# A change to a kernel

A Trainium2 kernel in raw Bass. Each change is traced through the code before it is run; then its result is given, and at the end why.

## The inputs

From the reference program:

~~~python
kernel_name = 'mk_xattn_ffn_d4_seqx_r8_f1ecb8'
~~~

The reference program's inputs, by name, type and shape:

~~~text
x: float32 [16, 64, 512]
ctx_4096: float32 [16, 64, 512]
L0_xattn_Wq: float32 [64, 64]
L0_xattn_bq: float32 [64]
L0_xattn_Wk: float32 [64, 64]
L0_xattn_bk: float32 [64]
L0_xattn_Wv: float32 [64, 64]
L0_xattn_bv: float32 [64]
L0_xattn_Wo: float32 [64, 64]
L0_xattn_bo: float32 [64]
L0_ffn_w_gate: float32 [256, 512]
L0_ffn_s_wgate: float32 [256]
L0_ffn_w_up: float32 [256, 512]
L0_ffn_s_wup: float32 [256]
L0_ffn_w_down: float32 [512, 256]
L0_ffn_s_wdown: float32 [512]
L0_ffn_inv_gate: float32 [512]
L0_ffn_inv_up: float32 [512]
L0_ffn_inv_inter: float32 [256]
L1_xattn_Wq: float32 [512, 4096]
L1_xattn_Wk: float32 [512, 1024]
L1_xattn_Wv: float32 [512, 1024]
L1_xattn_Wo: float32 [4096, 512]
L1_xattn_q_norm_w: float32 [128]
L1_xattn_k_norm_w: float32 [128]
L1_ffn_weight: float32 [512, 512]
L1_ffn_bias: float32 [512]
L2_xattn_Wq: float32 [512, 512]
L2_xattn_Wk: float32 [512, 128]
L2_xattn_Wv: float32 [512, 128]
L2_xattn_Wo: float32 [512, 512]
L2_ffn_A: float32 [64, 16, 512]
L2_ffn_B: float32 [64, 512, 16]
L2_ffn_Wr: float32 [64, 512]
L3_xattn_Wq: float32 [1536, 512]
L3_xattn_Wk: float32 [384, 512]
L3_xattn_Wv: float32 [384, 512]
L3_xattn_Wo: float32 [512, 1536]
L3_ffn_weight_q3: int32 [8192, 32]
L3_ffn_weight_ranges: float16 [8192, 2]
L3_ffn_bias: float16 [512]
~~~

## The kernel

This version passes the check below. Parts that the changes do not touch are left out, as marked.

~~~python
from contextlib import ExitStack
import numpy as np
import concourse.bass as bass
from concourse import mybir
F32 = mybir.dt.float32
F32R = mybir.dt.float32r
BF16 = mybir.dt.bfloat16
F16 = mybir.dt.float16
I32 = mybir.dt.int32
ALU = mybir.AluOpType
ACT = mybir.ActivationFunctionType
AX = mybir.AxisListType.X
ADD, SUB, MUL, MAX, MIN = ALU.add, ALU.subtract, ALU.mult, ALU.max, ALU.min
NT = 8
# ... lines 15 to 18 left out
BIG = 31448
def view(ap, offset, dims):
    return bass.AP(tensor=ap.tensor, offset=ap.offset + offset, ap=[list(ap.ap[0])] + [list(d) for d in dims])
# ... lines 22 to 25 left out
def pipeline(starts, stages, first=()):
    at = {s: i for i, s in enumerate(starts)}
# ... lines 28 to 40 left out
def stage_order():
# ... lines 42 to 83 left out
    f3 = ["f3_stats", "f3_rows", "f3_turn", "f3_mm"]
# ... lines 85 to 92 left out
    for _ in range(3):
        first, second = next(att0), next(att1)
# ... lines 95 to 130 left out
def psum_uses(stage, i):
# ... lines 132 to 175 left out
        return [(0, (3,)), (1, (4,))]
# ... lines 177 to 186 stand in the diff
        return [("p", (6 + i % 2,))]
# ... lines 188 to 194 left out
        self.bank, self.n = bank, n
# ... lines 196 to 204 left out
PSUM = psum_table()
def layer_norms():
    stats, rows = {}, {}
# ... lines 208 to 222 left out
class Gate:
    def __init__(self, e, own):
        self.e, self.own, self.n, self.met = e, own, 0, {}
    def wait_ge(self, sem, value):
        if value > self.met.get(sem.name, 0):
            self.e.wait_ge(sem, value)
            self.met[sem.name] = value
    def mark(self, ins):
        self.n += 1
        ins.then_inc(self.own, 1)
class PoolGate(Gate):
# ... lines 234 to 236 left out
    def to(self, sem):
        self.sent[sem.name] = self.sent.get(sem.name, 0) + 1
        self.last = sem, self.sent[sem.name]
        return sem, 1
class Signals:
    pass
def build_program(nc, d, out):
    ctx = ExitStack()
    with ctx:
        def sb(name, shape, dt=F32):
            return ctx.enter_context(nc.sbuf_tensor(name, shape, dt))
        def sem(name):
            return ctx.enter_context(nc.semaphore(name))
        S = Signals()
        full = [sem(f"bank{b}_full") for b in range(8)]
        free = [sem(f"bank{b}_free") for b in range(8)]
        for use in PSUM.values():
            use.full, use.free = full[use.bank], free[use.bank]
        S.dve, S.act, S.pool = sem("dve_step"), sem("act_step"), sem("pool_step")
        S.mv, S.rstd, S.xn = sem("ln_stats"), sem("ln_rstd"), sem("ln_rows")
        S.zero, S.zp, S.two = sem("dve_constants"), sem("pool_constants"), sem("l0_wo_masked")
        S.cp, S.qx, S.band = sem("l0_windows"), sem("l0_q_masked"), sem("l0_band")
        S.exp0, S.rc0, S.pn0 = sem("l0_exp"), sem("l0_reciprocal"), sem("l0_probs")
        S.mg, S.qs, S.qg, S.qu = sem("f0_smoothed"), sem("f0_step"), sem("f0_q_gate"), sem("f0_q_up")
        S.sg, S.sx, S.it, S.mi, S.qi = (sem("f0_gate"), sem("f0_exp"), sem("f0_inter"), sem("f0_inter_smoothed"),
                                        sem("f0_q_inter"))
        S.x0f, S.cth, S.ctl = sem("f0_x"), sem("ctx_high"), sem("ctx_low")
# ... lines 264 to 270 stand in the diff
        S.kx, S.e2, S.r2, S.p2 = sem("l2_k_masked"), sem("l2_exp"), sem("l2_reciprocal"), sem("l2_probs")
        S.nm, S.g2, S.w3f = sem("f2_max"), sem("f2_exp"), sem("f3_weight")
        D = Signals()
        D.x = [sem(f"d_row{t}") for t in range(NT)]
        D.cn = [sem(f"d_cn{k}") for k in range(2)]
        D.ident, D.nw, D.w0, D.f0, D.ct = sem("d_ident"), sem("d_nw"), sem("d_w0"), sem("d_f0"), sem("d_ct")
        D.wq1, D.wo1, D.kv1, D.w2q, D.mk = sem("d_wq1"), sem("d_wo1"), sem("d_kv1"), sem("d_w2q"), sem("d_masks")
        D.f1, D.x2, D.wb, D.w2o, D.f2, D.x3 = (sem("d_f1"), sem("d_x2"), sem("d_wb"), sem("d_w2o"), sem("d_f2"),
                                               sem("d_x3"))
        D.wo3, D.w3, D.f3, D.out = sem("d_wo3"), sem("d_w3"), sem("d_f3"), sem("d_out")
        banks = [ctx.enter_context(nc.psum_tensor(f"pb{i}", [128, 1024], F32)) for i in range(4)]
        def bank(use):
            return banks[use.bank // 2][:, 512 * (use.bank % 2):512 * (use.bank % 2) + 512]
# ... lines 284 to 296 left out
        CXf = [sb(n, [128, 8192])[:, :] for n in ("CXhf", "CXlf")]
        cT, LT = CXf[1], CXf[0]
        R0 = 0
        R1, RF, RW = R0 + 7224, R0 + 19512, R0 + 28376
        with ExitStack() as places:
            here = [0]
            def at(name, lo, n, dt=F32R):
                if lo > here[0]:
                    places.enter_context(nc.sbuf_tensor(f"before_{name}", [128, lo - here[0]], F32))
                here[0] = lo + n
                return places.enter_context(nc.sbuf_tensor(name, [128, n], dt))[:, :]
            woh, wol = at("woh", R1, 2048), at("wol", R1 + 2048, 2048)
            oh, ol = at("oh", R1 + 4096, 1024), at("ol", R1 + 5120, 1024)
            wqh, wql = at("wqh", R1 + 6144, 2048), at("wql", R1 + 8192, 2048)
            wkh, wkl = at("wkh", R1 + 10240, 1024), at("wkl", R1 + 11264, 1024)
            w2h, w2l = at("w2h", R0 + 27288, 1024), at("w2l", RW + 2048, 1024)
        with ExitStack() as places:
            here = [0]
# ... lines 315 to 322 stand in the diff
            w3fh, w3fl = at("w3fh", R0 + 12384, 2048), at("w3fl", R0 + 14432, 2048)
        big = sb("big", [128, BIG])
        def carve(lo, hi):
            pos = [lo]
# ... lines 327 to 333 left out
        def slots(al, n, size, dt=F32):
# ... lines 335 to 349 left out
        def q2_rows(b, rp):
            lo = (b % 2 * 2 + rp) * 2048 + b // 2 * 256 + 64
# ... lines 352 to 376 left out
        wq1, w1 = al(2048), al(1024)
        wo1 = [big[:, R1 + 2048:R1 + 4096]] + [big[:, RF:RF + 2048]] * 7
# ... lines 379 to 390 left out
        w2q, w2kv = al(2048).rearrange("p (c r n) -> p c r n", c=4, r=4), al(1024)
# ... lines 392 to 408 left out
        al = carve(R0, R0 + 8192)
        K3a, V3 = al(2048), al(6144).rearrange("p (b n) -> p b n", b=16)
        Q3 = carve(R0 + 9784, R0 + 11832)(2048)
# ... lines 412 to 418 stand in the diff
        E3, PT3 = slots(al, 2, 512), slots(al, 2, 512)
        b3h, b3 = al(512, F16), al(512)
        q3 = big[:, R0 + 14432:R0 + 16480].bitcast(I32)
        w3f = q3.bitcast(F32)
# ... lines 423 to 433 stand in the diff
        l2_done = PSUM["l2_c", 7, "p"]
        f2_done = PSUM["f2_o", 7, "p"]
        kv3_done = PSUM["l3_kv", 7, "v15"]
        def project_use(j):
            return PSUM["l1_d", j, "p"] if j < 64 else PSUM["l3_c", j - 64, "p"]
        def cn_place(t):
            return CPt[t % 2], D.cn[t % 2], 16 * (t // 2 + 1)
        def xn_user(kind, t):
            if kind == "l0":
                return PSUM["l0_project", 4 * t, "q"]
# ... lines 444 to 450 stand in the diff
                p = PSUM[kind + "_turn", t, "p"]
                xb = xn[:, XN[kind, t] % 2, :]
                on.wait_ge(S.xn, ROWS[kind, t] + 1)
# ... lines 454 to 629 left out
            def weigh(p, turned, hd, v_of, pt):
                on.wait_ge(turned.free, turned.n + 1)
                on.wait_ge(p.free, p.n)
                for s in range(2):
# ... lines 634 to 647 stand in the diff
                turn_probs(PSUM["l1_t", i, "p"], i, E1[i % 2])
            def l1_v(i):
                on.wait_ge(S.v, i + 1)
                weigh(PSUM["l1_v", i, "p"], PSUM["l1_t", i, "p"], 128, lambda s: v1[i % 4][:, s * 128:s * 128 + 128],
                      PT1[i % 2])
            def l1_d(i):
                n = weight_turn(i)
                if n is not None:
                    on.wait_ge(S.mx4, n + 1)
# ... lines 657 to 663 stand in the diff
            def f1_mm(t):
                p, turned, w = PSUM["f1_mm", t, "p"], PSUM["f1_turn", t, "p"], PSUM["l1_d", 34, "w4"]
# ... lines 666 to 668 left out
                x3 = quarters(xT4[t % 2])
# ... lines 670 to 672 left out
            def l2_kv(k):
                hf, which = divmod(k, 2)
                p = PSUM["l2_kv", k, "p"]
                on.wait_ge(S.w2l, 2)
# ... lines 677 to 783 left out
            def l3_kv(i):
                g = i // 2
                lt_ready("l3", 2 * g)
# ... lines 787 to 799 stand in the diff
                else:
                    on.wait_ge(S.w3kl, 6)
                    for b in range(4 * g, 4 * g + 4):
                        p = PSUM["l3_kv", i, f"v{b}"]
# ... lines 804 to 811 left out
            def l3_q(i):
                h, t = divmod(i, NT)
                if t % 4:
                    return
# ... lines 816 to 840 stand in the diff
                        c0 = (2 * (t % 4) + s) * 256 + k * 128
                        a = pe.matmul(bank(p)[:, (2 * s + k) * 128:(2 * s + k) * 128 + 128], Q3[0:96, c0:c0 + 128],
                                      k3_rows(2 * t + s, h), start=(s + k == 0),
# ... lines 844 to 847 left out
            def l3_v(i):
                h, t = divmod(i, NT)
                for b in (14, 15):
                    v3 = PSUM["l3_kv", 7, f"v{b}"]
                    on.wait_ge(v3.free, v3.n + 1)
# ... lines 853 to 860 stand in the diff
                on.wait_ge(S.f3l, 4)
# ... lines 862 to 869 left out
            do = dict(begin=begin, l0_project=l0_project, l0_scores=l0_scores, l0_turn=l0_turn, l0_weigh=l0_weigh,
# ... lines 871 to 874 left out
                      l3_v=l3_v, l3_c=l3_c, f3_mm=f3_mm)
# ... lines 876 to 880 left out
        def vector_program(v):
# ... lines 882 to 899 left out
            def rows(kind, t):
                n = STATS[kind, t]
                x_ready(kind, t)
                on.wait_ge(S.rstd, n + 1)
                if kind == "f0":
                    dst = xb0
                    on.wait_ge(S.mg, 2 * t)
                else:
                    k = XN[kind, t]
                    dst = xn[:, k % 2, :]
                    if k >= 2 and XN_AT[k - 2][0] == "f1":
                        on.wait_ge(S.mx4, 4 + XN_AT[k - 2][1] + 1)
                    elif k >= 2:
                        user = xn_user(*XN_AT[k - 2])
                        on.wait_ge(user.full, user.n + 1)
                v.tensor_scalar(dst, X[:, t, :], mv[:, n % 4, 0:1], rs[:, n % 4, :], SUB, MUL).then_inc(S.xn, 1)
# ... lines 916 to 924 left out
            def turn(kind, t):
                p, old = PSUM[kind + "_turn", t, "p"], None
                on.wait_ge(S.xh, SPLIT[kind, t] + 1)
                if kind == "l3":
                    old = PSUM["l2_s", 2 * t + 1, 1]
                elif kind == "f3":
                    old = PSUM[lt_user(kind, t)]
# ... lines 932 to 942 stand in the diff
                ex, top = s_[:, 0:16], s_[:, 16:32]
                on.mark(v.tensor_reduce(am, s3, AX, MAX, apply_absolute_value=True))
# ... lines 945 to 967 left out
                v.scalar_tensor_tensor(q4[n % 2].rearrange("p (g n) -> p g n", g=16), bc(top, 32), -1.0, r3_,
                                       MUL, MAX).then_inc(S.mx4, 1)
# ... lines 970 to 1021 left out
            def f0_gate(t):
# ... lines 1023 to 1029 left out
                v.scalar_tensor_tensor(g0, bank(p)[:, 0:256], s_[:, 1:2], sgw, MUL, MUL).then_inc(S.sg, 1)
                v.scalar_tensor_tensor(u0, bank(p)[:, 256:512], s_[:, 4:5], suw, MUL, MUL).then_inc(p.free, 1)
# ... lines 1032 to 1049 left out
            def f0_down(t):
                p, s_ = PSUM["f0_down", t, "p"], s0[t % 6]
                on.wait_ge(p.full, p.n + 1)
                v.scalar_tensor_tensor(xg0, bank(p), s_[:, 7:8], sdw, MUL, MUL).then_inc(p.free, 1)
# ... lines 1054 to 1070 stand in the diff
                on.wait_ge(S.rr, i + 1)
                if i >= 2:
                    turned = PSUM["l1_b", i - 2, "q"]
                    on.wait_ge(turned.full, turned.n + 1)
                v.tensor_tensor(quarters(qn[i % 2]), quarters(bank(p)),
                                bc(rr[i % 2][:, 0:4], 128), MUL).then_inc(p.free, 1)
# ... lines 1077 to 1079 left out
                    on.wait_ge(turned.full, turned.n + 1)
                v.tensor_tensor(kn[i % 2].rearrange("p (g n) -> p g n", g=2),
# ... lines 1082 to 1088 stand in the diff
                p, k = PSUM["l1_b", i, "q"], PSUM["l1_b", i, "k"]
                if i >= 2:
# ... lines 1091 to 1097 left out
                v.tensor_scalar(KT[i % 2], bank(k)[:, 0:256], wk_, None, MUL).then_inc(k.free, 1)
# ... lines 1099 to 1102 left out
                v.tensor_reduce(m[j % 2], quarters(bank(p)), AX, MAX, negate=True).then_inc(S.m, 1)
            def row_reciprocal(p, j, z, r):
# ... lines 1105 to 1128 stand in the diff
            def f1_norm(t):
                rows("f1", t)
# ... lines 1131 to 1136 left out
            def l2_a(b):
# ... lines 1138 to 1144 left out
                v.tensor_tensor(VX[b % 5], bank(p)[:, 0:128], M2, MUL).then_inc(p.free, 1)
# ... lines 1146 to 1203 left out
            def f2_h(t):
# ... lines 1205 to 1208 left out
                for n in range(2):
                    p = PSUM["f2_h", t, n]
                    on.wait_ge(p.full, p.n + 1)
                    v.tensor_tensor(hg[:, n * 512:n * 512 + 512].rearrange("p (g k) -> p g k", g=32),
                                    bank(p).rearrange("p (g k) -> p g k", g=32),
                                    bc(g5[t % 2][:, 32 * n:32 * n + 32], 16), MUL).then_inc(p.free, 1)
# ... lines 1215 to 1248 stand in the diff
                    c = slice(512 * j, 512 * j + 512)
                    v.tensor_tensor(w3fl[:, c], w3f[:, c], w3fh[:, c].bitcast(F32), SUB).then_inc(S.f3l, 1)
# ... lines 1251 to 1272 left out
        def scalar_program(a):
            on = Gate(a, S.act)
            def turn(kind, t):
# ... lines 1276 to 1279 left out
                if (kind, t) in SPLIT:
# ... lines 1281 to 1291 stand in the diff
                    a.dma_start(dst, d[name]).then_inc(D.w0, 16)
# ... lines 1293 to 1296 left out
                a.copy(bandb[0:16], band[0:16]).then_inc(S.band, 1)
            def l0_project(u):
# ... lines 1299 to 1306 left out
                a.copy(VW[u % 4], bank(p)).then_inc(p.free, 1)
            def q_and_k(u, t):
# ... lines 1309 to 1312 left out
                a.activation(qs[t % 2], bank(p), ACT.Identity, bias=bq0, scale=1.0).then_inc(p.free, 1)
# ... lines 1314 to 1346 left out
            def to_steps(x, rr_, n, done):
                on.wait_ge(S.qs, n)
                on.wait_ge(S.zero, 7)
                a.activation(x, x, ACT.Identity, bias=mgp, scale=rr_).then_inc(done, 1)
# ... lines 1351 to 1356 left out
            def ints(p, dst, n):
                on.wait_ge(p.full, p.n + 1)
                on.wait_ge(S.zero, 6)
                a.activation(dst, bank(p)[:, 0:n], ACT.Identity, bias=mg, scale=1.0).then_inc(p.free, 1)
# ... lines 1361 to 1366 left out
            def f0_gate(t):
                on.wait_ge(S.sg, t + 1)
                on.wait_ge(S.it, t)
                a.activation(e0, g0, ACT.Exp, scale=-1.0).then_inc(S.sx, 1)
# ... lines 1371 to 1374 left out
                ints(PSUM["f0_turn2", t, "p"], qiT, 256)
# ... lines 1376 to 1383 stand in the diff
                    if first + j or i >= 2:
# ... lines 1385 to 1390 left out
            def l1_q(i):
                h, t = divmod(i, NT)
                on.wait_ge(S.rr, i - 1)
                if i == 0:
                    read = PSUM["l0_scores", 4 * NT - 1, "S"]
# ... lines 1396 to 1402 stand in the diff
                squares(i, k, 4, 256).then_inc(S.ss, 1)
                if i >= 4:
                    o = PSUM["l1_v", i - 4, "p"]
                    on.wait_ge(o.full, o.n + 1)
# ... lines 1407 to 1417 stand in the diff
                p, k, s = PSUM["l1_b", i, "q"], PSUM["l1_b", i, "k"], PSUM["l1_s", i - 2, "p"]
# ... lines 1419 to 1423 left out
                a.activation(KT[i % 2], bank(k)[:, 0:256], ACT.Copy, scale=wk_).then_inc(k.free, 1)
# ... lines 1425 to 1435 left out
            def turn_probs(p, pt, weighed):
                on.wait_ge(p.full, p.n + 1)
# ... lines 1438 to 1451 stand in the diff
                turn_probs(PSUM["l1_t", i, "p"], PT1[i % 2], PSUM["l1_v", i - 2, "p"] if i >= 2 else None)
# ... lines 1453 to 1459 stand in the diff
            def l1_d(i):
                h, t = divmod(i, NT)
                n = weight_turn(i)
                if n is not None:
                    copy_bf16(PSUM["l1_d", i, "w4"], w4T[:, :, n * 128:n * 128 + 128])
# ... lines 1465 to 1471 stand in the diff
                    on.wait_ge(w.full, w.n + 1)
                copy_bf16(PSUM["f1_turn", t, "p"], quarters(xT4[t % 2]))
            def l2_kv(k):
                hf, which = divmod(k, 2)
                p, read = PSUM["l2_kv", k, "p"], PSUM["l1_k", 8 * NT - 1, "p"]
                on.wait_ge(read.full, read.n + 1)
# ... lines 1478 to 1486 left out
            def l2_q(n):
                for r in range(4):
# ... lines 1489 to 1491 left out
                    rows = q2_rows(4 * n, r // 2)
                    a.copy(view(rows, r % 2 * 64, [[256, 2], [4096, 2], [1, 64]]),
                           bank(p)[:, 0:256].rearrange("p (t b q) -> p t b q", t=2, b=2)).then_inc(p.free, 1)
            def l2_s(b):
                for rp in range(2):
                    p, s_ = PSUM["l2_s", b, rp], sm[(2 * b + rp) % 6]
                    on.wait_ge(p.free, p.n + 1)
                    a.activation(s_, s_, ACT.Exp, scale=0.25).then_inc(S.e2, 1)
# ... lines 1500 to 1508 left out
            def f2_a(t):
# ... lines 1510 to 1513 left out
                a.activation(g5[t % 2], s5[t % 2], ACT.Exp, bias=nm[t % 2][:, 0:1], scale=1.0).then_inc(S.g2, 1)
            def f2_b(t):
# ... lines 1516 to 1518 left out
                for n in range(2):
                    p = PSUM["f2_b", t, n]
                    on.wait_ge(p.full, p.n + 1)
# ... lines 1522 to 1531 stand in the diff
                on.wait_ge(l2_done.full, l2_done.n + 1)
# ... lines 1533 to 1539 stand in the diff
                        y = a.copy(k3_rows(0, h, 4), bank(p)[0:96, :])
                    else:
# ... lines 1542 to 1550 stand in the diff
                    return
                on.wait_ge(f2_done.full, f2_done.n + 1)
# ... lines 1553 to 1579 stand in the diff
                    on.wait_ge(kv3_done.full, kv3_done.n + 1)
                    a.copy(w3fh[:, 512 * j:512 * j + 512], w3f[:, 512 * j:512 * j + 512]).then_inc(S.f3h, 1)
            do = dict(begin=begin, l0_project=l0_project, l0_scores=l0_scores, l0_turn=l0_turn, l0_weigh=l0_weigh,
# ... lines 1583 to 1585 left out
                      l3_a=l3_a, l3_t=l3_t, l3_v=l3_v, l3_c=l3_c)
# ... lines 1587 to 1591 left out
        def pool_program(g):
# ... lines 1593 to 1718 left out
            def l3_c(i):
# ... lines 1720 to 1753 left out
        def sync_program(s):
            on = Gate(s, None)
            def load(dst, src, landed):
                s.dma_start(dst, src).then_inc(landed, 16)
# ... lines 1758 to 1807 left out
            def l1_d(i):
# ... lines 1809 to 1811 left out
                on.wait_ge(S.wol, 4 * (h + 2))
# ... lines 1813 to 1817 left out
            def f1_begin(_):
# ... lines 1819 to 1821 left out
                on.wait_ge(S.wol, 4)
# ... lines 1823 to 1826 left out
            def f2_begin(_):
# ... lines 1828 to 1834 left out
                load(w3kv, d["w3kv"], D.x3)
            def l3_begin(_):
                on.wait_ge(l2_done.full, l2_done.n + 1)
# ... lines 1838 to 1844 stand in the diff
                load(q3, d["q3"], D.f3)
                for c in range(4):
                    for k in range(2):
# ... lines 1848 to 1855 stand in the diff
                    on.wait_ge(S.w3l, 3 * (h + 2))
                    load(w3[h + 2], d["w3"][h + 2][:, 0:1536], D.w3)
# ... lines 1858 to 1865 stand in the diff
                    on.wait_ge(x.free, x.n + 1)
# ... lines 1867 to 1882 left out
def host_layout(i):
# ... lines 1884 to 1911 left out
    def rep(a, dt=np.float32):
        return np.tile(np.asarray(a)[None, :], (128, 1))
    def rows(w, k):
        return c(w.reshape(k, 128, -1).transpose(1, 0, 2))
# ... lines 1916 to 1921 left out
    w1 = np.zeros((8, 128, 5120), np.float32)
# ... lines 1923 to 1936 left out
    g = np.arange(128) // 16
    m["M2"] = (g[None, :] % 2 == (p // 64)[:, None]).astype(np.float32)
    m["km"] = (g[:, None] % 4 == np.arange(4)[None, :]).astype(np.float32)
# ... lines 1940 to 1950 stand in the diff
    for k, n in (("mn", 0), ("mx", 1)):
        m[k] = rows(np.repeat(rg[:, :, n].T, 32, axis=0), 4).reshape(128, 4, 2, 2, 128).transpose(0, 1, 3, 2, 4)
# ... lines 1953 to 1968 left out
~~~

## The check

Each version is built for the chip and then run in the instruction-level simulator with its race detector on. The run must end, and the outputs must be finite and agree with the reference within bounds. A version can fail by a data race, a semaphore race, a deadlock, NaN or inf, wrong values, a read of memory that it has not written, or a refusal by the build. The simulator fills memory that was never written with NaN and refuses most reads of bytes that still belong to an earlier tile. The race detector takes semaphore waits and drains, with what follows from them, as order. Queue order serves between TensorE's matmuls and transposes, except in the row-tile case below; on another engine it does not order a compute instruction's write after an earlier compute instruction's read, whatever the distance. It also counts as data races, when nothing orders them, two engines on one PSUM bank and 32-partition quadrant, reads included; two matmuls from different row tiles of one tiling mode into one bank and quadrant; and two Pool instructions in which different Q7 cores both read or both write the same 16 partitions, the cores being counted from each operand's start partition. A wait on an engine's compute instruction covers its earlier compute instructions. Most reads of SBUF or PSUM bytes last written under another tensor's name are refused, padding included.

## Change 1, to the kernel above

~~~diff
--- before.py
+++ after.py
@@ -177,10 +177,10 @@
     if stage in ("f2_h", "f2_b"):
         return [(0, sh), (1, sh)]
     if stage == "l3_kv":
-        return ([(f"k{h}", (1 + h % 2,)) for h in range(4)] if i % 2 == 0
+        return ([(f"k{c}", (1, 2)) for c in range(3)] if i % 2 == 0
                 else [(f"v{b}", (3 + b % 2,)) for b in range(2 * i - 2, 2 * i + 2)])
     if stage == "l3_q":
-        return [(k, (k % 2,)) for k in range(4)] if i % 4 == 0 else []
+        return [(c, (0, 1)) for c in range(3)] if i % 4 == 0 else []
     if stage in ("l3_a", "l3_t", "l3_v"):
         return [("p", ({"l3_a": 2, "l3_t": 4, "l3_v": 5}[stage],))]
     if stage == "l3_c":
@@ -264,7 +264,8 @@
         S.xh, S.ss, S.v, S.rr = sem("x_high"), sem("l1_squares"), sem("l1_v"), sem("l1_rms")
         S.wkh, S.wkl, S.w2h, S.w2l = sem("w1_high"), sem("w1_low"), sem("w2kv_high"), sem("w2kv_low")
         S.w3h, S.w3l, S.w3kh, S.w3kl = sem("w3_high"), sem("w3_low"), sem("w3kv_high"), sem("w3kv_low")
-        S.f3h, S.f3l = sem("f3_high"), sem("f3_low")
+        S.f3h, S.f3l, S.k3, S.q3 = sem("f3_high"), sem("f3_low"), sem("l3_k_heads"), sem("l3_q_heads")
+        S.wo3h, S.wo3l, S.oh3 = sem("wo3_high"), sem("wo3_low"), sem("l3_out_high")
         S.wqh, S.wql, S.woh, S.wol = sem("wq_high"), sem("wq_low"), sem("wo_high"), sem("wo_low")
         S.m, S.r, S.pn, S.oh = sem("att_max"), sem("att_reciprocal"), sem("att_probs"), sem("att_out_high")
         S.mx4, S.xb = sem("mxfp4"), sem("x_bias")
@@ -315,8 +316,8 @@
             w3h = at("w3h", R0 + 8192, 1536)
             w3kh = at("w3kh", R0 + 12384, 3072)
             w3l = at("w3l", R0 + 16992, 1536)
-            woh3, wol3 = at("woh3", R0 + 20064, 2048), at("wol3", R0 + 22112, 2048)
-            oh3, ol3 = at("oh3", R0 + 24160, 1024), at("ol3", R0 + 25184, 1024)
+            woh3, wol3 = at("woh3", R0 + 20064, 1536), at("wol3", R0 + 22112, 1536)
+            oh3, ol3 = at("oh3", R0 + 24160, 768), at("ol3", R0 + 25184, 768)
             w3kl = at("w3kl", RW, 3072)
         with ExitStack() as places:
             here = [0]
@@ -412,7 +413,7 @@
         rg = carve(R0 + 11832, R0 + 12384)(512)
         w3kv = big[:, RW:RW + 3072]
         w3 = [big[:, R0 + 16992:R0 + 18528]] + [big[:, R0 + 18528:R0 + 20064]] * 3
-        wo3 = [big[:, R0 + 22112:R0 + 24160]] + [big[:, R0 + 26208:R0 + 28256]] * 3
+        wo3 = [big[:, R0 + 22112:R0 + 23648]] + [big[:, R0 + 26208:R0 + 27744]] * 3
         al = carve(R0 + 28256, RW)
         m3, z3, r3 = slots(al, 2, 4), slots(al, 2, 4), slots(al, 2, 4)
         al = carve(RW, BIG)
@@ -423,11 +424,13 @@
         mn, mx = [x.bitcast(F16) for x in CXf]
         def range_rows(part, c):
             return view(part, c * 4096 + 6 * 512, [[512, 2], [384, 2], [1, 128]])
-        def k3_rows(b, h, n=1):
+        def third(c):
+            return slice(32 * c, 32 * c + 32)
+        def k3_rows(b, h, n=1, r=slice(0, 96)):
             g, k = divmod(b, 4)
             if g == 0:
-                return K3a[0:96, h * 512 + k * 128:h * 512 + k * 128 + 128 * n]
-            return view(CXf[k // 2][0:96], h * 2048 + (2 * g - 2 + k % 2) * 256,
+                return K3a[r, h * 512 + k * 128:h * 512 + k * 128 + 128 * n]
+            return view(CXf[k // 2][r], h * 2048 + (2 * g - 2 + k % 2) * 256,
                         ([[256, n]] if n > 1 else []) + [[192, 2], [1, 64]])
         l0_done = PSUM["l0_out", 4 * NT - 1, "o"]
         l1_done = PSUM["l1_d", 8 * NT - 1, "p"]
@@ -444,7 +447,7 @@
             return PSUM[{"l1": "l1_turn", "l2": "l2_turn", "f2": "f2_turn", "l3": "l3_turn", "f3": "f3_turn"}[kind], t, "p"]
         def lt_user(kind, t):
             return {"l1": None, "l2": ("l1_k", 56 + t, "p"), "f2": ("l2_q", t // 2, 3), "l3": ("f2_h", t, 1),
-                    "f3": ("l3_q", 24 + t // 4 * 4, 3)}[kind]
+                    "f3": ("l3_q", 24 + t // 4 * 4, 2)}[kind]
         def tensor_program(pe):
             on = Gate(pe, None)
             def turn(kind, t):
@@ -634,14 +637,15 @@
                     a = pe.matmul(bank(p)[0:hd, s * 256:s * 256 + 256], v_of(s), pt[:, s * 256:s * 256 + 256],
                                   start=(s == 0), stop=True, skip_group_check=True)
                 a.then_inc(p.full, 1)
-            def project(p, o, hd, k, parts):
+            def project(p, o, size, k, parts):
                 on.wait_ge(o.free, o.n + 1)
                 on.wait_ge(p.free, p.n)
                 n = 0
-                for h in range(4):
+                for c in range(size):
                     for x, y in three(*parts):
-                        a = pe.matmul(bank(p), x[0:hd, 512 * k + h * 128:512 * k + h * 128 + 128],
-                                      y[0:hd, 512 * h:512 * h + 512], start=(n == 0), stop=(n == 11))
+                        lo = (size * k + c) * 128
+                        a = pe.matmul(bank(p), x[:, lo:lo + 128], y[:, 512 * c:512 * c + 512], start=(n == 0),
+                                      stop=(n == 3 * size - 1))
                         n += 1
                 a.then_inc(p.full, 1)
             def l1_t(i):
@@ -657,7 +661,7 @@
                     on.wait_ge(S.zero, 1)
                     turn_b(PSUM["l1_d", i, "w4"], q4[n % 2])
                 on.wait_ge(S.wol, 4 * (i // NT) + 4)
-                project(PSUM["l1_d", i, "p"], PSUM["l1_v", i, "p"], 128, i % 2, (oh, ol, woh, wol))
+                project(PSUM["l1_d", i, "p"], PSUM["l1_v", i, "p"], 4, i % 2, (oh, ol, woh, wol))
             def f1_turn(t):
                 on.wait_ge(S.mx4, 4 + t + 1)
                 turn_b(PSUM["f1_turn", t, "p"], q4[t % 2])
@@ -787,13 +791,13 @@
                 lt_ready("l3", 2 * g + 1)
                 if i % 2 == 0:
                     on.wait_ge(S.w3kl, 3)
-                    for h in range(4):
-                        p = PSUM["l3_kv", i, f"k{h}"]
+                    for k in range(3):
+                        p = PSUM["l3_kv", i, f"k{k}"]
                         on.wait_ge(p.free, p.n)
                         n = 0
                         for c in range(4):
                             for x, y in three(CXh, CXl, w3kh, w3kl):
-                                a = pe.matmul(bank(p)[0:96, :], y[:, c * 384 + h * 96:c * 384 + h * 96 + 96],
+                                a = pe.matmul(bank(p), y[:, c * 384 + k * 128:c * 384 + k * 128 + 128],
                                               kv_rows(x, c, 4 * g, 4), start=(n == 0), stop=(n == 11))
                                 n += 1
                         a.then_inc(p.full, 1)
@@ -816,25 +820,23 @@
                 on.wait_ge(S.w3l, 3 * h + 3)
                 for tt in range(t, t + 4):
                     lt_ready("l3", tt)
-                for k in range(4):
+                for k in range(3):
                     p = PSUM["l3_q", i, k]
                     on.wait_ge(p.free, p.n)
                     n = 0
                     for c in range(4):
                         for x, y in three(CXh, CXl, w3h, w3l):
-                            a = pe.matmul(bank(p)[0:96, :], y[:, c * 384 + k * 96:c * 384 + k * 96 + 96],
+                            a = pe.matmul(bank(p), y[:, c * 384 + k * 128:c * 384 + k * 128 + 128],
                                           x_tiles(x, c, t, 4), start=(n == 0), stop=(n == 11))
                             n += 1
                     a.then_inc(p.full, 1)
             def l3_a(i):
                 h, t = divmod(i, NT)
-                p, q, k3 = PSUM["l3_a", i, "p"], PSUM["l3_q", i // 4 * 4, 3], PSUM["l3_kv", 6, "k3"]
-                on.wait_ge(q.free, q.n + 1)
-                q = PSUM["l3_q", i // 4 * 4, 2]
-                on.wait_ge(q.free, q.n + 1)
-                on.wait_ge(k3.free, k3.n + 1)
-                k3 = PSUM["l3_kv", 6, "k2"]
-                on.wait_ge(k3.free, k3.n + 1)
+                p = PSUM["l3_a", i, "p"]
+                for c in (1, 2):
+                    q, k3 = PSUM["l3_q", i // 4 * 4, c], PSUM["l3_kv", 6, f"k{c}"]
+                    on.wait_ge(q.free, q.n + 1)
+                    on.wait_ge(k3.free, k3.n + 1)
                 on.wait_ge(p.free, p.n)
                 for s in range(2):
                     for k in range(2):
@@ -853,8 +855,8 @@
                 weigh(PSUM["l3_v", i, "p"], PSUM["l3_t", i, "p"], 96, lambda s: V3[:, 2 * t + s, h * 96:h * 96 + 96],
                       PT3[i % 2])
             def l3_c(i):
-                on.wait_ge(S.wol, 32 + 4 * (i // NT) + 4)
-                project(PSUM["l3_c", i, "p"], PSUM["l3_v", i, "p"], 96, i % 2, (oh3, ol3, woh3, wol3))
+                on.wait_ge(S.wo3l, 3 * (i // NT) + 3)
+                project(PSUM["l3_c", i, "p"], PSUM["l3_v", i, "p"], 3, i % 2, (oh3, ol3, woh3, wol3))
             def f3_mm(t):
                 p = PSUM["f3_mm", t, "p"]
                 lt_ready("f3", t)
@@ -932,11 +934,11 @@
                 if old is not None:
                     on.wait_ge(old.full, old.n + 1)
                 v.tensor_tensor(x_tile(CXl, t), quarters(bank(p)), x_tile(CXh, t).bitcast(F32), SUB).then_inc(p.free, 1)
-            def low_parts(lo, hi, raw, hd, n, high, low, s, first=0):
-                for j in range(first, n):
+            def low_parts(lo, hi, raw, n, high, low, s):
+                for j in range(n):
                     c = slice(512 * j, 512 * j + 512)
                     on.wait_ge(high, n * s + j + 1)
-                    v.tensor_tensor(lo[0:hd, c], raw[0:hd, c], hi[0:hd, c].bitcast(F32), SUB).then_inc(low, 1)
+                    v.tensor_tensor(lo[:, c], raw[:, c], hi[:, c].bitcast(F32), SUB).then_inc(low, 1)
             def mxfp4(src, n):
                 am, s_ = am4[n % 2], s4[n % 2]
                 s3 = src.rearrange("p (g n) -> p g n", g=16)
@@ -1054,17 +1056,17 @@
             def l1_begin(_):
                 on.wait_ge(D.nw, 32)
                 on.mark(v.scalar_tensor_tensor(wk_, qw, 128 ** -0.5, kw, MUL, MUL))
-                low_parts(wql, wqh, wq1, 128, 4, S.wqh, S.wql, 0)
-                low_parts(wkl, wkh, w1, 128, 2, S.wkh, S.wkl, 0)
+                low_parts(wql, wqh, wq1, 4, S.wqh, S.wql, 0)
+                low_parts(wkl, wkh, w1, 2, S.wkh, S.wkl, 0)
                 marks.wk = on.n
             def l1_k(i):
                 h, t = divmod(i, NT)
                 if t == NT - 1 and h < 7:
-                    low_parts(wql, wqh, wq1, 128, 4, S.wqh, S.wql, h + 1)
+                    low_parts(wql, wqh, wq1, 4, S.wqh, S.wql, h + 1)
                 if i == 3:
-                    low_parts(wol, woh, wo1[0], 128, 4, S.woh, S.wol, 0)
+                    low_parts(wol, woh, wo1[0], 4, S.woh, S.wol, 0)
                 if i == 60:
-                    low_parts(w2l, w2h, w2kv, 128, 2, S.w2h, S.w2l, 0)
+                    low_parts(w2l, w2h, w2kv, 2, S.w2h, S.w2l, 0)
             def l1_n(i):
                 h, t = divmod(i, NT)
                 p, k = PSUM["l1_q", i, "p"], PSUM["l1_k", i, "p"]
@@ -1082,7 +1084,7 @@
                                 bank(k).rearrange("p (g n) -> p g n", g=2)[:, :, 0:128],
                                 bc(rr[i % 2][:, 4:6], 128), MUL).then_inc(k.free, 1)
                 if t == NT - 1 and h < 7:
-                    low_parts(wkl, wkh, w1, 128, 2, S.wkh, S.wkl, h + 1)
+                    low_parts(wkl, wkh, w1, 2, S.wkh, S.wkl, h + 1)
             def l1_b(i):
                 if i >= 7 * NT:
                     return
@@ -1105,24 +1107,22 @@
                 on.wait_ge(p.free, p.n + 1)
                 on.wait_ge(S.pn, j - 1)
                 v.reciprocal(r[j % 2], z[j % 2]).then_inc(S.r, 1)
-            def out_low(p, j, hd, high, low):
-                k = 512 * (j % 2)
-                hi, lo = [x[0:hd, k:k + 512].rearrange("p (h b q) -> p b h q", h=4, b=2) for x in (high, low)]
-                on.wait_ge(S.oh, j + 1)
-                v.tensor_tensor(lo, bank(p)[0:hd].rearrange("p (b h q) -> p b h q", b=2, h=4), hi.bitcast(F32),
-                                SUB).then_inc(p.free, 1)
             def l1_s(i):
                 row_max(PSUM["l1_s", i, "p"], i, PSUM["l1_s", i - 2, "p"] if i >= 2 else None, m1)
             def l1_z(i):
                 row_reciprocal(PSUM["l1_s", i, "p"], i, z1, r1)
             def l1_v(i):
-                out_low(PSUM["l1_v", i, "p"], i, 128, oh, ol)
+                p, k = PSUM["l1_v", i, "p"], 512 * (i % 2)
+                hi, lo = [x[:, k:k + 512].rearrange("p (h b q) -> p b h q", h=4, b=2) for x in (oh, ol)]
+                on.wait_ge(S.oh, i + 1)
+                v.tensor_tensor(lo, bank(p).rearrange("p (b h q) -> p b h q", b=2, h=4), hi.bitcast(F32),
+                                SUB).then_inc(p.free, 1)
             def l1_d(i):
                 h, t = divmod(i, NT)
                 n = weight_quant(i)
                 add_x(t, PSUM["l1_d", i, "p"])
                 if t == NT - 1 and h < 7:
-                    low_parts(wol, woh, wo1[h + 1], 128, 4, S.woh, S.wol, h + 1)
+                    low_parts(wol, woh, wo1[h + 1], 4, S.woh, S.wol, h + 1)
                 if n is not None:
                     on.wait_ge(D.f1, 32)
                     mxfp4(wr4[:, n, :], n)
@@ -1215,34 +1215,78 @@
             def f2_o(t):
                 add_x(t, PSUM["f2_o", t, "p"])
             def l3_begin(_):
-                low_parts(w3kl, w3kh, w3kv, 128, 6, S.w3kh, S.w3kl, 0)
+                low_parts(w3kl, w3kh, w3kv, 6, S.w3kh, S.w3kl, 0)
             def l3_kv(i):
                 if i == 4:
-                    low_parts(w3l, w3h, w3[0], 128, 3, S.w3h, S.w3l, 0)
+                    low_parts(w3l, w3h, w3[0], 3, S.w3h, S.w3l, 0)
+                on.wait_ge(l2_done.full, l2_done.n + 1)
                 if i % 2 == 0:
+                    g = i // 2
+                    if g:
+                        read = PSUM["l3_kv", i - 1, f"v{4 * g - 1}"]
+                        on.wait_ge(read.full, read.n + 1)
+                    for c in range(3):
+                        p = PSUM["l3_kv", i, f"k{c}"]
+                        on.wait_ge(S.k3, 3 * g + c + 1)
+                        on.wait_ge(p.full, p.n + 1)
+                        if g == 0:
+                            y = v.tensor_copy(k3_rows(0, 3, 4, third(c)), bank(p)[96:128, :])
+                        else:
+                            for s in range(2):
+                                y = v.tensor_copy(k3_rows(4 * g + 2 * s, 3, 2, third(c)),
+                                                  bank(p)[96:128, 256 * s:256 * s + 256]
+                                                  .rearrange("p (t w n) -> p t w n", t=2, w=2))
+                        y.then_inc(p.free, 1)
                     return
-                on.wait_ge(l2_done.full, l2_done.n + 1)
                 for b in range(2 * i - 2, 2 * i + 2):
                     p = PSUM["l3_kv", i, f"v{b}"]
                     on.wait_ge(p.full, p.n + 1)
                     v.tensor_copy(V3[:, b, :], bank(p)[:, 0:384]).then_inc(p.free, 1)
             def l3_main(_):
-                low_parts(wol3, woh3, wo3[0], 96, 4, S.woh, S.wol, 8)
+                low_parts(wol3, woh3, wo3[0], 3, S.wo3h, S.wo3l, 0)
             def l3_q(i):
                 h, t = divmod(i, NT)
+                if t % 4:
+                    return
+                if i == 0:
+                    on.wait_ge(f2_done.full, f2_done.n + 1)
+                else:
+                    s = PSUM["l3_a", i - 1, "p"]
+                    on.wait_ge(s.full, s.n + 1)
+                for c in range(3):
+                    p = PSUM["l3_q", i, c]
+                    on.wait_ge(S.q3, 3 * (i // 4) + c + 1)
+                    on.wait_ge(p.full, p.n + 1)
+                    v.tensor_scalar(Q3[third(c)].rearrange("p (b h q) -> p b h q", h=4, q=64)[:, :, 3, :],
+                                    bank(p)[96:128, :].rearrange("p (b q) -> p b q", b=8), 96 ** -0.5, None,
+                                    MUL).then_inc(p.free, 1)
                 if t == 4 and h < 3:
-                    low_parts(w3l, w3h, w3[h + 1], 128, 3, S.w3h, S.w3l, h + 1)
+                    low_parts(w3l, w3h, w3[h + 1], 3, S.w3h, S.w3l, h + 1)
             def l3_a(i):
                 row_max(PSUM["l3_a", i, "p"], 64 + i, PSUM["l3_a", i - 2, "p"] if i >= 2 else None, m3)
             def l3_z(i):
                 row_reciprocal(PSUM["l3_a", i, "p"], 64 + i, z3, r3)
             def l3_v(i):
-                out_low(PSUM["l3_v", i, "p"], 64 + i, 96, oh3, ol3)
+                p, k = PSUM["l3_v", i, "p"], 384 * (i % 2)
+                hi, lo = [x[:, k:k + 384].rearrange("p (h b q) -> p h b q", h=3, b=2) for x in (oh3, ol3)]
+                o = bank(p).rearrange("p (b h q) -> p h b q", b=2, h=4)
+                on.wait_ge(p.full, p.n + 1)
+                if i >= 2:
+                    w = PSUM["l3_c", i - 2, "p"]
+                    on.wait_ge(w.full, w.n + 1)
+                for c in range(3):
+                    on.mark(v.tensor_copy(hi[96:128, c], o[third(c), 3]))
+                on.wait_ge(S.oh3, i + 1)
+                v.tensor_tensor(lo[0:96], o[0:96, 0:3], hi[0:96].bitcast(F32), SUB)
+                on.wait_ge(S.dve, on.n)
+                for c in range(3):
+                    y = v.tensor_tensor(lo[96:128, c], o[third(c), 3], hi[96:128, c].bitcast(F32), SUB)
+                y.then_inc(p.free, 1)
             def l3_c(i):
                 h, t = divmod(i, NT)
                 add_x(t, PSUM["l3_c", i, "p"])
                 if t == NT - 1 and h < 3:
-                    low_parts(wol3, woh3, wo3[h + 1], 96, 4, S.woh, S.wol, 9 + h)
+                    low_parts(wol3, woh3, wo3[h + 1], 3, S.wo3h, S.wo3l, h + 1)
                 if 8 <= i < 16 and i % 2 == 0:
                     j = (i - 8) // 2
                     on.wait_ge(S.f3h, j + 1)
@@ -1281,11 +1325,11 @@
                     a.copy(x_tile(CXh, t), quarters(bank(p))).then_inc(S.xh, 1)
                 else:
                     a.copy(x_tile(LT, t), quarters(bank(p))).then_inc(p.free, 1)
-            def high_parts(hi, raw, hd, n, loaded, n_loaded, high):
+            def high_parts(hi, raw, n, loaded, n_loaded, high):
                 on.wait_ge(loaded, n_loaded)
                 for j in range(n):
                     c = slice(512 * j, 512 * j + 512)
-                    a.copy(hi[0:hd, c], raw[0:hd, c]).then_inc(high, 1)
+                    a.copy(hi[:, c], raw[:, c]).then_inc(high, 1)
             def begin(_):
                 for dst, name in ((wq0, "wq0"), (wk0, "wk0"), (wv0, "wv0"), (wob, "wo0"), (bq0, "bq0"), (bk0, "bk0"),
                                   (bo0, "bo0"), (bv0, "bv0"), (hm, "hm"), (hmo, "hmo"), (pad, "pad"), (band[0:16], "band")):
@@ -1376,8 +1420,8 @@
             def l1_begin(_):
                 read = PSUM["l0_scores", 4 * NT - 1, "S"]
                 on.wait_ge(read.full, read.n + 1)
-                high_parts(wqh, wq1, 128, 4, D.wq1, 16, S.wqh)
-                high_parts(wkh, w1, 128, 2, D.kv1, 16, S.wkh)
+                high_parts(wqh, wq1, 4, D.wq1, 16, S.wqh)
+                high_parts(wkh, w1, 2, D.kv1, 16, S.wkh)
             def squares(i, p, first, width):
                 on.wait_ge(p.full, p.n + 1)
                 for j in range(4 if first == 0 else 2):
@@ -1396,7 +1440,7 @@
                     on.wait_ge(read.full, read.n + 1)
                 squares(i, PSUM["l1_q", i, "p"], 0, 128)
                 if t == NT - 1 and h < 7:
-                    high_parts(wqh, wq1, 128, 4, D.wq1, 16 * (h + 2), S.wqh)
+                    high_parts(wqh, wq1, 4, D.wq1, 16 * (h + 2), S.wqh)
             def l1_k(i):
                 h, t = divmod(i, NT)
                 k = PSUM["l1_k", i, "p"]
@@ -1407,11 +1451,11 @@
                 a.copy(v1[i % 4].rearrange("p (s n) -> p s n", s=2),
                        bank(k).rearrange("p (s n) -> p s n", s=2)[:, :, 128:256]).then_inc(S.v, 1)
                 if t == NT - 1 and h < 7:
-                    high_parts(wkh, w1, 128, 2, D.kv1, 16 * (h + 2), S.wkh)
+                    high_parts(wkh, w1, 2, D.kv1, 16 * (h + 2), S.wkh)
                 if i == 3:
-                    high_parts(woh, wo1[0], 128, 4, D.wo1, 16, S.woh)
+                    high_parts(woh, wo1[0], 4, D.wo1, 16, S.woh)
                 if i == 60:
-                    high_parts(w2h, w2kv, 128, 2, D.x2, 16, S.w2h)
+                    high_parts(w2h, w2kv, 2, D.x2, 16, S.w2h)
             def l1_b(i):
                 if i < 7 * NT:
                     return
@@ -1438,14 +1482,6 @@
                 if weighed is not None:
                     on.wait_ge(weighed.full, weighed.n + 1)
                 a.copy(pt, bank(p)).then_inc(p.free, 1)
-            def out_high(p, j, hd, high):
-                k = 512 * (j % 2)
-                if j >= 2:
-                    w = project_use(j - 2)
-                    on.wait_ge(w.full, w.n + 1)
-                on.wait_ge(p.full, p.n + 1)
-                a.copy(high[0:hd, k:k + 512].rearrange("p (h b q) -> p b h q", h=4, b=2),
-                       bank(p)[0:hd].rearrange("p (b h q) -> p b h q", b=2, h=4)).then_inc(S.oh, 1)
             def l1_s(i):
                 exps(PSUM["l1_s", i, "p"], i, m1, E1[i % 2], z1, PSUM["l1_t", i - 2, "p"] if i >= 2 else None)
             def l1_t(i):
@@ -1453,7 +1489,13 @@
             def l1_v(i):
                 if i == 0:
                     on.wait_ge(l0_done.full, l0_done.n + 1)
-                out_high(PSUM["l1_v", i, "p"], i, 128, oh)
+                p, k = PSUM["l1_v", i, "p"], 512 * (i % 2)
+                if i >= 2:
+                    w = PSUM["l1_d", i - 2, "p"]
+                    on.wait_ge(w.full, w.n + 1)
+                on.wait_ge(p.full, p.n + 1)
+                a.copy(oh[:, k:k + 512].rearrange("p (h b q) -> p b h q", h=4, b=2),
+                       bank(p).rearrange("p (b h q) -> p b h q", b=2, h=4)).then_inc(S.oh, 1)
             def copy_bf16(p, dst):
                 on.wait_ge(p.full, p.n + 1)
                 a.copy(dst, quarters(bank(p).bitcast(BF16)[:, 0:512])).then_inc(p.free, 1)
@@ -1465,7 +1507,7 @@
                 if t == NT - 1 and h < 7:
                     w = PSUM["l1_d", i, "p"]
                     on.wait_ge(w.full, w.n + 1)
-                    high_parts(woh, wo1[h + 1], 128, 4, D.wo1, 16 * (h + 2), S.woh)
+                    high_parts(woh, wo1[h + 1], 4, D.wo1, 16 * (h + 2), S.woh)
             def f1_turn(t):
                 if t >= 2:
                     w = PSUM["f1_mm", t - 2, "p"]
@@ -1522,10 +1564,10 @@
                     a.copy(hT[:, n * 512:n * 512 + 512], bank(p)).then_inc(p.free, 1)
             def l3_begin(_):
                 on.wait_ge(l2_done.full, l2_done.n + 1)
-                high_parts(w3kh, w3kv, 128, 6, D.x3, 16, S.w3kh)
+                high_parts(w3kh, w3kv, 6, D.x3, 16, S.w3kh)
             def l3_kv(i):
                 if i == 4:
-                    high_parts(w3h, w3[0], 128, 3, D.w3, 16, S.w3h)
+                    high_parts(w3h, w3[0], 3, D.w3, 16, S.w3h)
                 if i % 2:
                     return
                 g = i // 2
@@ -1533,7 +1575,7 @@
                 if g:
                     read = PSUM["l3_kv", i - 1, f"v{4 * g - 1}"]
                     on.wait_ge(read.full, read.n + 1)
-                for h in range(4):
+                for h in range(3):
                     p = PSUM["l3_kv", i, f"k{h}"]
                     on.wait_ge(p.full, p.n + 1)
                     if g == 0:
@@ -1542,9 +1584,9 @@
                         for s in range(2):
                             y = a.copy(k3_rows(4 * g + 2 * s, h, 2), bank(p)[0:96, 256 * s:256 * s + 256]
                                        .rearrange("p (t w n) -> p t w n", t=2, w=2))
-                    y.then_inc(p.free, 1)
+                    y.then_inc(S.k3, 1)
             def l3_main(_):
-                high_parts(woh3, wo3[0], 96, 4, D.wo3, 16, S.woh)
+                high_parts(woh3, wo3[0], 3, D.wo3, 16, S.wo3h)
             def l3_q(i):
                 h, t = divmod(i, NT)
                 if t % 4:
@@ -1553,27 +1595,33 @@
                 if i:
                     s = PSUM["l3_a", i - 1, "p"]
                     on.wait_ge(s.full, s.n + 1)
-                for k in range(4):
+                for k in range(3):
                     p = PSUM["l3_q", i, k]
                     on.wait_ge(p.full, p.n + 1)
                     a.activation(Q3[0:96].rearrange("p (b h q) -> p b h q", h=4, q=64)[:, :, k, :],
                                  bank(p)[0:96, :].rearrange("p (b q) -> p b q", b=8), ACT.Copy,
-                                 scale=96 ** -0.5).then_inc(p.free, 1)
+                                 scale=96 ** -0.5).then_inc(S.q3, 1)
                 if t == 4 and h < 3:
-                    high_parts(w3h, w3[h + 1], 128, 3, D.w3, 16 * (h + 2), S.w3h)
+                    high_parts(w3h, w3[h + 1], 3, D.w3, 16 * (h + 2), S.w3h)
             def l3_a(i):
                 on.wait_ge(kv3_done.full, kv3_done.n + 1)
                 exps(PSUM["l3_a", i, "p"], 64 + i, m3, E3[i % 2], z3, PSUM["l3_t", i - 2, "p"] if i >= 2 else None)
             def l3_t(i):
                 turn_probs(PSUM["l3_t", i, "p"], PT3[i % 2], PSUM["l3_v", i - 2, "p"] if i >= 2 else None)
             def l3_v(i):
-                out_high(PSUM["l3_v", i, "p"], 64 + i, 96, oh3)
+                p, k = PSUM["l3_v", i, "p"], 384 * (i % 2)
+                if i >= 2:
+                    w = PSUM["l3_c", i - 2, "p"]
+                    on.wait_ge(w.full, w.n + 1)
+                on.wait_ge(p.full, p.n + 1)
+                a.copy(oh3[0:96, k:k + 384].rearrange("p (h b q) -> p h b q", h=3, b=2),
+                       bank(p)[0:96].rearrange("p (b h q) -> p h b q", b=2, h=4)[:, 0:3]).then_inc(S.oh3, 1)
             def l3_c(i):
                 h, t = divmod(i, NT)
                 if t == NT - 1 and h < 3:
                     w = PSUM["l3_c", i, "p"]
                     on.wait_ge(w.full, w.n + 1)
-                    high_parts(woh3, wo3[h + 1], 96, 4, D.wo3, 16 * (h + 2), S.woh)
+                    high_parts(woh3, wo3[h + 1], 3, D.wo3, 16 * (h + 2), S.wo3h)
                 if 8 <= i < 16 and i % 2 == 0:
                     j = (i - 8) // 2
                     on.wait_ge(S.w3f, j + 1)
@@ -1838,7 +1886,7 @@
                 load(w3[0], d["w3"][0][:, 0:1536], D.w3)
             def l3_main(_):
                 on.wait_ge(f2_done.full, f2_done.n + 1)
-                load(wo3[0], d["w3"][0][:, 1536:3584], D.wo3)
+                load(wo3[0], d["w3"][0][:, 1536:3072], D.wo3)
                 on.wait_ge(S.w3l, 3)
                 load(w3[1], d["w3"][1][:, 0:1536], D.w3)
                 on.wait_ge(kv3_done.full, kv3_done.n + 1)
@@ -1848,8 +1896,8 @@
                         load(range_rows(mn, c)[:, :, k, :], d["mn"][:, c, k], D.f3)
                         load(range_rows(mx, c)[:, :, k, :], d["mx"][:, c, k], D.f3)
                 load(b3h, d["b3"], D.f3)
-                on.wait_ge(S.wol, 36)
-                load(wo3[1], d["w3"][1][:, 1536:3584], D.wo3)
+                on.wait_ge(S.wo3l, 3)
+                load(wo3[1], d["w3"][1][:, 1536:3072], D.wo3)
             def l3_q(i):
                 h, t = divmod(i, NT)
                 if t == 4 and h < 2:
@@ -1858,8 +1906,8 @@
             def l3_c(i):
                 h, t = divmod(i, NT)
                 if t == NT - 1 and h < 2:
-                    on.wait_ge(S.wol, 32 + 4 * (h + 2))
-                    load(wo3[h + 2], d["w3"][h + 2][:, 1536:3584], D.wo3)
+                    on.wait_ge(S.wo3l, 3 * (h + 2))
+                    load(wo3[h + 2], d["w3"][h + 2][:, 1536:3072], D.wo3)
             def end(_):
                 for t in range(NT):
                     x = PSUM["f3_mm", t, "p"]
@@ -1940,11 +1988,13 @@
     m["wr"] = rows(i["L2_ffn_Wr"].T, 4)
     m["wa"] = rows(i["L2_ffn_A"].reshape(1024, 512).T, 4)
     m["wb"] = rows(i["L2_ffn_B"].transpose(0, 2, 1).reshape(1024, 512), 8)
-    m["w3kv"] = np.concatenate([rows(i[f"L3_xattn_W{n}"].T, 4).reshape(128, 1536) for n in "kv"], 1)
-    w3 = np.zeros((4, 128, 3584), np.float32)
+    packed = np.concatenate([np.r_[96 * k:96 * k + 96, 288 + 32 * k:320 + 32 * k] for k in range(3)])
+    m["w3kv"] = np.concatenate([rows(i["L3_xattn_Wk"][packed].T, 4).reshape(128, 1536),
+                                rows(i["L3_xattn_Wv"].T, 4).reshape(128, 1536)], 1)
+    w3 = np.zeros((4, 128, 3072), np.float32)
     for h in range(4):
-        w3[h, :, :1536] = rows(i["L3_xattn_Wq"][h * 384:h * 384 + 384].T, 4).reshape(128, 1536)
-        w3[h, :96, 1536:] = i["L3_xattn_Wo"][:, h * 384:h * 384 + 384].T.reshape(4, 96, 512).transpose(1, 0, 2).reshape(96, 2048)
+        w3[h, :, :1536] = rows(i["L3_xattn_Wq"][h * 384 + packed].T, 4).reshape(128, 1536)
+        w3[h, :, 1536:] = rows(i["L3_xattn_Wo"][:, h * 384 + packed].T, 3).reshape(128, 1536)
     m["w3"] = w3
     m["q3"] = rows(i["L3_ffn_weight_q3"].reshape(512, 512).T, 4).reshape(128, 2048)
     rg = i["L3_ffn_weight_ranges"].reshape(512, 16, 2)
~~~

### Trace

1. The diff in order.
- `psum_uses`: `l3_kv` even goes from four uses k0..k3 to three on banks (1, 2); `l3_q` goes from four to three on (0, 1).
- New semaphores: S.k3, S.q3, S.wo3h, S.wo3l, S.oh3.
- `woh3`/`wol3` shrink to 1536 columns, `oh3`/`ol3` to 768, and the raw `wo3` slices to 1536.
- `third(c)` is new and `k3_rows` gains a partition slice. `lt_user` for f3 uses key 2.
- `project` takes a chunk count. PE `l3_kv`/`l3_q` make 128-row outputs, and `l3_a`/`l3_c` waits change.
- `low_parts`/`high_parts` lose `hd` (and `first` in `low_parts`).
- Vector: `out_low` is inlined in `l1_v`; `l3_kv`, `l3_q` and `l3_v` gain work on partitions 96..127.
- Scalar: `out_high` is inlined; `l3_kv`/`l3_q` signal S.k3/S.q3 instead of `p.free`; `l3_v` copies partitions 0..95.
- Sync: the wo3 loads are narrower, and those after `wo3[0]` wait on S.wo3l. Host: `packed` row order, and `w3` becomes (4, 128, 3072).

2. Is the host packing consistent? For k = 0, `np.r_[0:96, 288:320]` gives 128 rows: head 0, then the first 32 rows of head 3. k = 1 gives 96..191 and 320..351; k = 2 gives 192..287 and 352..383. All 384 rows appear once, and Wq, Wk and the Wo columns all use `packed`. `rows(..., 3)` makes [128, 3, 512], which is 1536 columns and agrees with `[:, 1536:3072]` and the `wo3` slices. Consistent.

3. The K path. PE writes k0, k1, k2 over two allowed banks, waiting on `p.free`. Scalar copies `bank(p)[0:96, ...]` and increments S.k3, reaching 3g+c+1 after copy c of group g. Vector waits `S.k3 >= 3 * g + c + 1` (1, 2, 3 for g = 0; 7, 8, 9 for g = 2; 12 at the end), then reads partitions 96..127 and increments `p.free`. So a bank is freed only after both reads, and the two engines are ordered on it. Does k2 deadlock on its bank? It needs the earlier use's free, which needs Scalar's copy and then Vector's copy of that earlier use; neither needs k2. No cycle there.

4. K addresses. Vector writes head 3 at `third(c)`. For g = 0 that is K3a columns 1536..2047 and 512 source columns. For g = 3, s = 0 the view starts at 6144 + 4·256 = 7168 and ends by 7168 + 512 = 7680, below 8192. `view` keeps `ap.offset`, so the start partition 32c is kept too. The overwritten CX columns are guarded by `read = PSUM["l3_kv", i - 1, f"v{4 * g - 1}"]` for g > 0, and `l2_done` now precedes the branch. Each copy has a PSUM source and an SBUF destination, so the quadrant rule for two SBUF inputs is not involved.

5. The Q path. Scalar raises S.q3 three times per i in 0, 4, ..., 28; Vector waits for `3 * (i // 4) + c + 1`, from 1 to 24. `Q3[third(c)]` viewed as b h q is 8·4·64 = 2048, and `[:, :, 3, :]` is [32, 8, 64], equal to `bank(p)[96:128, :]` as [32, 8, 64]. Vector's overwrite waits for `l3_a` i-1, as Scalar's does. PE then waits for the free of c = 1 and c = 2; through S.q3 and the earlier Vector instructions these cover all six writes. The same holds for K with k1 and k2 of i = 6. Closed.

6. `project` for l3: `lo = (3 * k + c) * 128` runs 0..256 for even i and 384..640 for odd i, within 768 columns. The moving slices end at 1536, and stop falls at n = 8 of nine matmuls. For l1 with size 4, stop is 11. S.wo3l counts three per h, and PE waits for `3 * (i // NT) + 3`: 3 for h = 0, 12 for h = 3. Good.

7. Scalar `l3_v`. `weigh` writes `bank(p)[0:hd, s * 256:s * 256 + 256]`, so a bank row is (b = 2, h = 4, q = 64). Scalar's source is rearranged `"p (b h q) -> p h b q"` and then `[:, 0:3]`, giving [96, 3, 2, 64]. Its destination, `oh3[0:96, k:k + 384]` with h = 3, b = 2, becomes [96, 3, 2, 64]. The shapes agree.

8. Vector `l3_v`. `hi, lo` use `"p (h b q) -> p h b q"` with h=3, b=2, so each is [128, 3, 2, 64]. The PSUM side is `o = bank(p).rearrange("p (b h q) -> p b h q", b=2, h=4)`, so `o` is [128, 2, 4, 64]: dim 1 is b, not h. Does `o[third(c), 3]` then pick head 3? It indexes dim 1, whose size is 2, with 3.

9. Following step 8 for i = 0, c = 0. The destination `hi[96:128, 0]` is [32, 2, 64]. The source index 3 on a dim of size 2 is outside the axis. If the index were taken unchecked, the step of b is 256 columns, so the start is 3·256 = 768 within a 512-column bank view. Bank 5 is the upper half of its pair tensor, so column 512 + 768 = 1280 of 1024: past the tensor. The shape left would be [32, 4, 64], 256 elements a row against 128 in the destination. No reading of the line makes it a legal operand pair.

10. The next line has the same defect independently: `v.tensor_tensor(lo[0:96], o[0:96, 0:3], hi[0:96].bitcast(F32), SUB)`. `lo[0:96]` is [96, 3, 2, 64], 384 elements a row. `o[0:96, 0:3]` asks for three of two b entries; clipped it is [96, 2, 4, 64], 512 elements, and unclipped [96, 3, 4, 64], 768. Neither equals 384. The order that Scalar's line uses would give [96, 3, 2, 64], and the last loop's `o[third(c), 3]` would be [32, 2, 64]; so the fault lies in the order of `o` alone.

11. Remaining ordering in that function: the `on.mark` copies are followed by `on.wait_ge(S.dve, on.n)` before `hi[96:128]` is read back, S.oh3 orders Scalar's part, and `l3_c` i-2 guards the reuse of the half. In the last subtracts only one input is in SBUF. Nothing else stands out.

12. Weighing. The K, Q, projection and weight changes trace through. The Vector `l3_v` operand is formed while the program is being built, with an index outside its axis and shapes that cannot match, on every i from 0 to 31. It does not depend on any schedule. The forecast is that the build stops at this line. Less likely, the index is let through and shows as an access out of bounds.

Verdict before the run: the build refuses it (chance of passing: 3 in 100).

### Result

The version failed with a data race.

~~~text
PsumBankConflict: PSUM bank conflict (core 0): DVE READ(pb2) and the earlier Activation READ(pb2) both use PSUM bank 5, partitions 0-31, and nothing orders them: the earlier instruction is Activation instruction #1399 and engine DVE is only synchronized with Activation instructions through #1398.
Prior Instruction I-16250 : ACT TensorCopy wait:S[bank5_full]>=134 out=[dt.float32r@oh3_set:[[768, 96], [1, 384]]] in=[dt.float32@pb2_set+512:[[1024, 96], [64, 3], [256, 2], [1, 64]]]  update:S[l3_out_high]++1
Current Instruction I-12693 : DVE TensorCopy wait:S[bank5_full]>=134 out=[dt.float32r@oh3_set+73728:[[768, 32], [1, 128]]] in=[dt.float32@pb2_set+704:[[1024, 32], [256, 2], [1, 64]]]  update:S[dve_step]++1
~~~

## Trying a fix

Activation instruction #1399, the `a.copy` of `l3_v`, reads bank 5 on 96 partitions and raises l3_out_high (`S.oh3`). The DVE copy with source `o[third(c), 3]` reads the same bank on 32 partitions. Both wait only for bank5_full>=134, so they can overlap in partitions 0-31; two engines' reads suffice for a conflict. The change set `on.wait_ge(S.oh3, i + 1)` after the three copies, so step 11 is wrong that it orders Scalar's part. The DVE source starts at 704 = 512 + 3·64 with two runs of 64, 256 apart: head 3 was addressed, contrary to the build refusal forecast from steps 8 to 10. The repair must put the wait before the copies. The K and Q paths already wait for `S.k3` and `S.q3` before reading.

~~~diff
--- before.py
+++ after.py
@@ -1275,7 +1275,7 @@
                     w = PSUM["l3_c", i - 2, "p"]
                     on.wait_ge(w.full, w.n + 1)
+                on.wait_ge(S.oh3, i + 1)
                 for c in range(3):
                     on.mark(v.tensor_copy(hi[96:128, c], o[third(c), 3]))
-                on.wait_ge(S.oh3, i + 1)
                 v.tensor_tensor(lo[0:96], o[0:96, 0:3], hi[0:96].bitcast(F32), SUB)
                 on.wait_ge(S.dve, on.n)
~~~

Every Vector read of the bank now follows Scalar's copy of the same `i`, and `p.free` still comes from the last Vector subtract. Scalar's copy needs only `p.full` and the projection of `i - 2`, so the earlier wait adds no cycle. The count stays `i + 1`, one increment per call. What remains is a second fault hidden behind this one, perhaps in wo3 handover or in left-out stage order; passing is likely. Chance of passing: 85 in 100.

The patched version passed the check.

The run confirms that waiting for `S.oh3` before the three copies orders the two engines' reads; nothing was run on a chip. This cures the fault and gives up only an overlap that the bank cannot allow. The forecast's second fault did not show.

## Why change 1 failed

The deciding rule stands in the check and on the Trainium skill's PSUM page: two engines on one bank and quadrant collide, reads included. That page measured a ScalarE read against a VectorE read raising the error, mostly with wrong data. Before the change, `out_low` waited for `S.oh` ahead of Vector's one read of the bank. A chip would be harmed wherever the reads overlap.

The trace in hindsight. Step 11 had the place and closed it wrongly: it wrote "S.oh3 orders Scalar's part" without setting that wait against the three copies above it. Steps 3 and 5 had tested that very order for K and Q, where the wait on S.k3 or S.q3 comes before Vector's read.

Steps 8 to 10 took dim 1 of `o` to be b, and step 12 forecast a refusal from it. The message refutes this: its Vector operand is head 3 with two b entries. The program was built, and the patched version leaves the `o` line untouched and passes, so that fault does not exist. The order with b before h that step 8 quotes for `o` is not the order that was built. Step 8's shape [128, 2, 4, 64] for `o` is therefore false, and so are the operand shapes that steps 9 and 10 built on it.

To carry over. When a change splits the evacuation of one PSUM bank between ScalarE and VectorE, check that wherever their reads share a 32-partition quadrant a wait puts one engine's read after the other's, since a shared wait on the producer leaves the two reads unordered.
